# A change to a kernel

A Trainium2 kernel in Tile. Each change is traced through the code before it is run; then its result is given, and at the end why.

## The inputs

The reference program's inputs, by name, type and shape:

~~~text
x: float32 [16, 112, 512]
ctx_2048: float32 [16, 375, 512]
mask_BxS2_bf1: bool [16, 375]
L0_xattn_Wq: float32 [512, 512]
L0_xattn_Wk: float32 [512, 512]
L0_xattn_Wv: float32 [512, 512]
L0_xattn_Wo: float32 [512, 512]
L0_xattn_ln_gamma: float32 [512]
L0_xattn_ln_beta: float32 [512]
L0_xattn_gate: float32 [1]
L1_xattn_ln1_w: float32 [512]
L1_xattn_ln1_b: float32 [512]
L1_xattn_ln2_w: float32 [512]
L1_xattn_ln2_b: float32 [512]
L1_xattn_maa_x: float32 [512]
L1_xattn_maa_w1: float32 [512, 160]
L1_xattn_maa_w2: float32 [5, 32, 512]
L1_xattn_maa_stack: float32 [1, 5, 512]
L1_xattn_time_decay: float32 [512]
L1_xattn_td_w1: float32 [512, 64]
L1_xattn_td_w2: float32 [64, 512]
L1_xattn_u: float32 [32, 16, 1]
L1_xattn_Wr: float32 [512, 512]
L1_xattn_Wk: float32 [512, 512]
L1_xattn_Wv: float32 [512, 512]
L1_xattn_Wg: float32 [512, 512]
L1_xattn_Wo: float32 [512, 512]
L1_xattn_gn_w: float32 [512]
L1_xattn_gn_b: float32 [512]
L1_xattn_ffn_maa_k: float32 [512]
L1_xattn_ffn_maa_r: float32 [512]
L1_xattn_Wfk: float32 [512, 512]
L1_xattn_Wfr: float32 [512, 512]
L1_xattn_Wfv: float32 [512, 512]
~~~

## The kernel

This version passes the check below.

~~~python
from contextlib import ExitStack
import concourse.bass as bass
import concourse.tile as tile
from concourse import mybir
from concourse._compat import with_exitstack
F32 = mybir.dt.float32
U8 = mybir.dt.uint8
AF = mybir.ActivationFunctionType
ALU = mybir.AluOpType
PSUM = bass.MemoryType.PSUM
P = 128
B, T, D, S = 16, 112, 512, 375
H0, HD = 16, 32
NC = D // P
SC, NSC = 125, 3
GB = 4
NG = B // GB
N = GB * T
NS = 16
HC = P // NS
DM, DD, NF = 32, 64, 5
EPS = 1e-5
BIG = 1e30
(R_G0, R_B0, R_W1, R_B1, R_W2, R_B2, R_MX, R_MS, R_TD, R_U, R_GW, R_GB, R_FK, R_FR, R_GATE) = (
    0, 1, 2, 3, 4, 5, 6, 7, 12, 13, 14, 15, 16, 17, 18)
NR = 19
C_ID, C_MEAN, C_GMEAN, C_GSUM, C_WIN, C_SEL = 0, 128, 256, 384, 512, 760
NCONST = C_SEL + NS * P
@with_exitstack
def xattn_rwkv_kernel(ctx: ExitStack, tc: tile.TileContext, ins: dict, out: bass.AP):
    nc = tc.nc
    keep = ctx.enter_context(tc.tile_pool(name="keep", bufs=1))
    consts = keep.tile([P, NCONST], F32, name="consts")
    vecs = keep.tile([P, NR, NC], F32, name="vecs")
    st01 = keep.tile([P, 2, NC, B], F32, name="st01")
    s0 = keep.tile([P, NC, NS, B], F32, name="s0")
    eps = keep.tile([P, 1], F32, name="eps")
    tgate = keep.tile([P, 1], F32, name="tgate")
    ident = consts[:, C_ID : C_ID + P]
    mean_w = consts[:, C_MEAN : C_MEAN + P]
    gmean_w = consts[:, C_GMEAN : C_GMEAN + P]
    gsum_w = consts[:, C_GSUM : C_GSUM + P]
    def vec(row, c):
        return vecs[:, row, c : c + 1]
    nc.sync.dma_start(consts, ins["consts"])
    nc.sync.dma_start(vecs, ins["vecs"])
    nc.vector.memset(eps, EPS)
    nc.scalar.activation(tgate, vec(R_GATE, 0), AF.Tanh)
    def weights(pool, name, engine):
        w = pool.tile([P, NC, D], F32, name=name)
        engine.dma_start(w, ins[name])
        return w
    xg = []
    for g in range(NG):
        xt = keep.tile([P, NC, N], F32, name=f"x_{g}")
        xg.append(xt)
    w1 = ctx.enter_context(tc.tile_pool(name="w1", bufs=1))
    late = {}
    with ExitStack() as c0:
        w0 = c0.enter_context(tc.tile_pool(name="w0", bufs=1))
        grp = c0.enter_context(tc.tile_pool(name="grp", bufs=1))
        ctxp = c0.enter_context(tc.tile_pool(name="ctxp", bufs=2))
        kvp = c0.enter_context(tc.tile_pool(name="kvp", bufs=2))
        hp = c0.enter_context(tc.tile_pool(name="hp", bufs=3))
        sm = c0.enter_context(tc.tile_pool(name="sm", bufs=3))
        ps_mm = c0.enter_context(tc.tile_pool(name="ps_mm", bufs=2, space=PSUM))
        ps_s = c0.enter_context(tc.tile_pool(name="ps_s", bufs=2, space=PSUM))
        ps_t = c0.enter_context(tc.tile_pool(name="ps_t", bufs=2, space=PSUM))
        ps_o = c0.enter_context(tc.tile_pool(name="ps_o", bufs=2, space=PSUM))
        def load_context(b):
            raw = ctxp.tile([SC, NSC, D], F32, tag="ctx", name=f"ctx_{b}")
            nc.sync.dma_start(raw, ins["ctx"][b].rearrange("(c p) d -> p c d", p=SC))
            return raw
        wq = weights(w0, "wq", nc.sync)
        nc.sync.dma_start(xg[0], ins["x"][:, :, 0:N])
        raws = {0: load_context(0)}
        wk = weights(w0, "wk", nc.sync)
        wv = weights(w0, "wv", nc.sync)
        mrow_u8 = w0.tile([T, B * S], U8, name="mrow_u8")
        nc.gpsimd.dma_start(mrow_u8, ins["mask_row"].partition_broadcast(T))
        mcol_u8 = w0.tile([SC, B * NSC], U8, name="mcol_u8")
        nc.gpsimd.dma_start(mcol_u8, ins["mask_col"])
        mcol = w0.tile([SC, B * NSC], F32, name="mcol")
        nc.vector.tensor_copy(mcol, mcol_u8)
        wo = weights(w0, "wo", nc.gpsimd)
        nc.gpsimd.dma_start(st01, ins["st01"])
        nc.gpsimd.dma_start(s0, ins["s0"])
        def normalise(b):
            raw = raws[b]
            st = sm.tile([SC, NSC, 6], F32, tag="st", name=f"st_{b}")
            mv = sm.tile([SC, NSC, 2], F32, tag="mv", name=f"mv_{b}")
            for c in range(NSC):
                nc.vector.bn_stats(st[:, c, :], raw[:, c, :])
                nc.vector.bn_aggr(mv[:, c, :], st[:, c, :])
            rs = sm.tile([SC, NSC], F32, tag="rs", name=f"rs_{b}")
            nc.scalar.activation(rs, mv[:, :, 1], AF.Sqrt, bias=eps[:SC])
            nc.vector.reciprocal(rs, rs)
            for c in range(NSC):
                nc.vector.tensor_scalar(
                    raw[:, c, :], raw[:, c, :], mv[:, c, 0:1], rs[:, c : c + 1],
                    ALU.subtract, ALU.mult,
                )
        def keys_values(b):
            raw = raws.pop(b)
            aT = ctxp.tile([P, NC, S], F32, tag="aT", name=f"aT_{b}", bufs=1)
            for k in range(NC):
                pt = ps_mm.tile([P, 512], F32, tag="mm", name=f"pa_{b}_{k}")
                for c in range(NSC):
                    nc.tensor.transpose(
                        pt[:, c * SC : (c + 1) * SC], raw[:, c, k * P : (k + 1) * P],
                        ident[:SC, :SC],
                    )
                nc.scalar.activation(
                    aT[:, k, :], pt[:, :S], AF.Identity, bias=vec(R_B0, k), scale=vec(R_G0, k)
                )
            kT = kvp.tile([P, NC, S], F32, tag="kT", name=f"kT_{b}")
            for m in range(NC):
                pk = ps_mm.tile([P, 512], F32, tag="mm", name=f"pk_{b}_{m}")
                for k in range(NC):
                    nc.tensor.matmul(
                        pk[:, :S], wk[:, k, m * P : (m + 1) * P], aT[:, k, :],
                        start=(k == 0), stop=(k == NC - 1),
                    )
                nc.scalar.copy(kT[:, m, :], pk[:, :S])
            v = kvp.tile([SC, NSC, H0, HD + 1], F32, tag="v", name=f"v_{b}")
            for c in range(NSC):
                pv = ps_mm.tile([SC, D], F32, tag="mm", name=f"pv_{b}_{c}")
                for k in range(NC):
                    nc.tensor.matmul(
                        pv, aT[:, k, c * SC : (c + 1) * SC], wv[:, k, :],
                        start=(k == 0), stop=(k == NC - 1),
                    )
                mc = mcol[:, b * NSC + c : b * NSC + c + 1]
                nc.vector.tensor_scalar(
                    v[:, c, :, 0:HD], pv.rearrange("p (h d) -> p h d", d=HD), mc, None, ALU.mult
                )
                nc.gpsimd.tensor_copy(v[:, c, :, HD], mc.broadcast_to([SC, H0]))
            return kT, v
        def queries(g):
            qT = grp.tile([P, NC, N], F32, tag="qT", name=f"qT_{g}")
            for m in range(NC):
                pq = ps_mm.tile([P, 512], F32, tag="mm", name=f"pq_{g}_{m}")
                for k in range(NC):
                    nc.tensor.matmul(
                        pq[:, :N], wq[:, k, m * P : (m + 1) * P], xg[g][:, k, :],
                        start=(k == 0), stop=(k == NC - 1),
                    )
                nc.scalar.activation(qT[:, m, :], pq[:, :N], AF.Copy, scale=-(HD ** -0.5))
            return qT
        def attention(b, qT, kT, v, oT):
            t0 = (b % GB) * T
            mb = hp.tile([T, S], F32, tag="mb", name=f"mb_{b}", bufs=2)
            nc.gpsimd.tensor_scalar(
                mb, mrow_u8[:, b * S : (b + 1) * S], -BIG, BIG, ALU.mult, ALU.add
            )
            o = kvp.tile([T, D], F32, tag="o", name=f"o_{b}")
            prob, probT, po = {}, {}, {}
            def scores(h):
                m, r = h // 4, 32 * (h % 4)
                pss = ps_s.tile([T, 512], F32, tag="s", name=f"ps_{b}_{h}")
                nc.tensor.matmul(
                    pss[:, :S], qT[r : r + HD, m, t0 : t0 + T], kT[r : r + HD, m, :],
                    start=True, stop=True,
                )
                sc = hp.tile([T, S], F32, tag="sc", name=f"sc_{b}_{h}")
                mn = sm.tile([T, 1], F32, tag="mn", name=f"mn_{b}_{h}")
                nc.vector.tensor_tensor_reduce(
                    sc, pss[:, :S], mb, 1.0, 3.0e38, ALU.add, ALU.min, mn
                )
                pr = hp.tile([T, S], F32, tag="pr", name=f"pr_{b}_{h}")
                nc.scalar.activation(pr, sc, AF.Exp, bias=mn, scale=-1.0)
                prob[h] = pr
            def transposed(h):
                pr = prob.pop(h)
                pt = ps_t.tile([SC, NSC, T], F32, tag="t", name=f"pt_{b}_{h}")
                for c in range(NSC):
                    nc.tensor.transpose(
                        pt[:, c, :], pr[:, c * SC : (c + 1) * SC], ident[:T, :T]
                    )
                prT = hp.tile([SC, NSC, T], F32, tag="prT", name=f"prT_{b}_{h}")
                nc.vector.tensor_copy(prT, pt)
                probT[h] = prT
            def outputs(h):
                prT = probT.pop(h)
                half, hh = h // 8, h % 8
                if hh == 0:
                    po[half] = ps_o.tile([T, 8, HD + 1], F32, tag="o", name=f"po_{b}_{half}")
                for c in range(NSC):
                    nc.tensor.matmul(
                        po[half][:, hh, :], prT[:, c, :], v[:, c, h, :],
                        start=(c == 0), stop=(c == NSC - 1),
                    )
                if hh == 7:
                    rd = sm.tile([T, 8], F32, tag="rd", name=f"rd_{b}_{half}")
                    nc.vector.reciprocal(rd, po[half][:, :, HD])
                    nc.vector.tensor_tensor(
                        o[:, half * 256 : (half + 1) * 256].rearrange("p (h d) -> p h d", d=HD),
                        po[half][:, :, 0:HD],
                        rd.unsqueeze(2).broadcast_to([T, 8, HD]),
                        ALU.mult,
                    )
            for i in range(H0 + 3):
                if i < H0:
                    scores(i)
                if 0 <= i - 2 < H0:
                    transposed(i - 2)
                if 0 <= i - 3 < H0:
                    outputs(i - 3)
            pt = ps_mm.tile([P, NC, T], F32, tag="mm", name=f"pot_{b}")
            for m in range(NC):
                nc.tensor.transpose(pt[:, m, :], o[:, m * P : (m + 1) * P], ident[:T, :T])
            nc.scalar.copy(oT[:, :, t0 : t0 + T], pt)
        def project(g, oT):
            for m in range(NC):
                pp = ps_mm.tile([P, 512], F32, tag="mm", name=f"pp_{g}_{m}")
                for k in range(NC):
                    nc.tensor.matmul(
                        pp[:, :N], wo[:, k, m * P : (m + 1) * P], oT[:, k, :],
                        start=(k == 0), stop=(k == NC - 1),
                    )
                nc.vector.scalar_tensor_tensor(
                    xg[g][:, m, :], pp[:, :N], tgate, xg[g][:, m, :], ALU.mult, ALU.add
                )
        normalise(0)
        for b in range(B):
            g = b // GB
            if b % GB == 0:
                qT = queries(g)
                oT = grp.tile([P, NC, N], F32, tag="oT", name=f"oT_{g}")
                if g + 1 < NG:
                    nc.sync.dma_start(xg[g + 1], ins["x"][:, :, (g + 1) * N : (g + 2) * N])
            if b + 1 < B:
                raws[b + 1] = load_context(b + 1)
                normalise(b + 1)
            kT, v = keys_values(b)
            attention(b, qT, kT, v, oT)
            if b % GB == GB - 1:
                project(g, oT)
            if b == 1:
                maa1 = w1.tile([P, NC, NF * DM], F32, name="maa1")
                nc.gpsimd.dma_start(maa1, ins["maa1"])
                maa2a = w1.tile([4 * DM, D], F32, name="maa2a")
                nc.gpsimd.dma_start(maa2a, ins["maa2"][0 : 4 * DM, :])
                maa2b = w1.tile([DM, D], F32, name="maa2b")
                nc.gpsimd.dma_start(maa2b, ins["maa2"][4 * DM : NF * DM, :])
                td1 = w1.tile([P, NC, DD], F32, name="td1")
                nc.gpsimd.dma_start(td1, ins["td1"])
                td2 = w1.tile([DD, D], F32, name="td2")
                nc.gpsimd.dma_start(td2, ins["td2"])
                for name in ("wk1", "wv1", "wr1", "wg1"):
                    late[name] = weights(w1, name, nc.gpsimd)
    w2 = ctx.enter_context(tc.tile_pool(name="w2", bufs=1))
    act = ctx.enter_context(tc.tile_pool(name="act", bufs=1))
    tmp = ctx.enter_context(tc.tile_pool(name="tmp", bufs=3))
    rec = ctx.enter_context(tc.tile_pool(name="rec", bufs=2))
    ps_mm = ctx.enter_context(tc.tile_pool(name="ps_mm1", bufs=3, space=PSUM))
    ps_b = ctx.enter_context(tc.tile_pool(name="ps_b", bufs=2, space=PSUM))
    ps_a = ctx.enter_context(tc.tile_pool(name="ps_a", bufs=1, space=PSUM))
    for name in ("wo1", "wfk", "wfr", "wfv"):
        late[name] = weights(w2, name, nc.sync)
    gn_w = lambda c: vec(R_GW, c)
    gn_b = lambda c: vec(R_GB, c)
    def mm_tile(name):
        return ps_mm.tile([P, N], F32, tag="mm", name=name)
    def inverse_std(var, name):
        r = tmp.tile([P, N], F32, tag="rstd", name=name, bufs=1)
        nc.scalar.activation(r, var, AF.Sqrt, bias=eps)
        nc.vector.reciprocal(r, r)
        return r
    def layer_norm(src, dst, sq, rw, rb, name):
        mean = mm_tile(f"{name}_mean")
        for c in range(NC):
            nc.tensor.matmul(mean, mean_w, src[:, c, :], start=(c == 0), stop=(c == NC - 1))
        nc.vector.tensor_tensor(
            dst, src, mean.unsqueeze(1).broadcast_to([P, NC, N]), ALU.subtract
        )
        var = mm_tile(f"{name}_var")
        for c in range(NC):
            nc.scalar.activation(sq[:, c, :], dst[:, c, :], AF.Square)
            nc.tensor.matmul(var, mean_w, sq[:, c, :], start=(c == 0), stop=(c == NC - 1))
        r = inverse_std(var, f"{name}_r")
        for c in range(NC):
            nc.vector.tensor_tensor(dst[:, c, :], dst[:, c, :], r, ALU.mult)
            nc.scalar.activation(
                dst[:, c, :], dst[:, c, :], AF.Identity, bias=vec(rb, c), scale=vec(rw, c)
            )
    def token_shift(a, dst, which, g):
        a3 = a.rearrange("p c (b t) -> p (c b) t", t=T)
        d3 = dst.rearrange("p c (b t) -> p (c b) t", t=T)
        nc.vector.tensor_tensor(
            d3[:, :, 1:T], a3[:, :, 0 : T - 1], a3[:, :, 1:T], ALU.subtract
        )
        nc.vector.tensor_tensor(
            dst.rearrange("p c (b t) -> p c b t", t=T)[:, :, :, 0],
            st01[:, which, :, g * GB : (g + 1) * GB],
            a.rearrange("p c (b t) -> p c b t", t=T)[:, :, :, 0],
            ALU.subtract,
        )
    def matmul4(w, m, rhs, name):
        ps = mm_tile(name)
        for k in range(NC):
            nc.tensor.matmul(
                ps, w[:, k, m * P : (m + 1) * P], rhs[:, k, :],
                start=(k == 0), stop=(k == NC - 1),
            )
        return ps
    def recurrence(g, c, kT, wT, vT, rT):
        k_c, w_c, v_c, r_c = kT[:, c, :], wT[:, c, :], vT[:, c, :], rT[:, c, :]
        ruk = tmp.tile([P, N], F32, tag="tmp", name=f"ruk_{g}_{c}")
        nc.vector.scalar_tensor_tensor(ruk, r_c, vec(R_U, c), k_c, ALU.mult, ALU.mult)
        p_ruk = mm_tile(f"pruk_{g}_{c}")
        nc.tensor.matmul(p_ruk, gsum_w, ruk, start=True, stop=True)
        own = tmp.tile([P, N], F32, tag="tmp", name=f"own_{g}_{c}")
        nc.vector.tensor_tensor(own, p_ruk, v_c, ALU.mult)
        acc = ps_a.tile([P, N], F32, tag="acc", name=f"acc_{g}_{c}")
        k_prev = k_c.rearrange("p (b t) -> p b t", t=T)[:, :, 0 : T - 1]
        pending = []
        def summed(j, st):
            for e in range(2):
                lo = C_WIN + (NS - 1 - (j + e)) * HC
                nc.tensor.matmul(
                    acc, consts[:, lo : lo + P], st[:, e, :],
                    start=(j + e == 0), stop=(j + e == NS - 1),
                )
        for j in range(0, NS, 2):
            vb = ps_b.tile([P, 2, 512], F32, tag="vb", name=f"vb_{g}_{c}_{j}")
            kv = rec.tile([P, 2, N], F32, tag="kv", name=f"kv_{g}_{c}_{j}")
            st = rec.tile([P, 2, N], F32, tag="st", name=f"st_{g}_{c}_{j}")
            kv4 = kv.rearrange("p e (b t) -> p e b t", t=T)
            nc.scalar.copy(kv4[:, :, :, 0], s0[:, c, j : j + 2, g * GB : (g + 1) * GB])
            for e in range(2):
                at = C_SEL + (j + e) * P
                nc.tensor.matmul(
                    vb[:, e, :N], consts[:, at : at + P], v_c, start=True, stop=True
                )
                nc.vector.tensor_tensor(
                    kv4[:, e, :, 1:T],
                    vb[:, e, :N].rearrange("p (b t) -> p b t", t=T)[:, :, 0 : T - 1],
                    k_prev,
                    ALU.mult,
                )
                nc.vector.tensor_tensor_scan(
                    st[:, e, :], w_c, kv[:, e, :], 0.0, ALU.mult, ALU.add
                )
            nc.gpsimd.tensor_tensor(
                st, st, r_c.unsqueeze(1).broadcast_to([P, 2, N]), ALU.mult
            )
            pending.append((j, st))
            if len(pending) > 1:
                summed(*pending.pop(0))
        summed(*pending.pop(0))
        nc.vector.tensor_tensor(k_c, acc, own, ALU.add)
    for g in range(NG):
        x = xg[g]
        xa = act.tile([P, NC, N], F32, tag="xa", name=f"xa_{g}")
        sx = act.tile([P, NC, N], F32, tag="sx", name=f"sx_{g}")
        mix = act.tile([P, NC, N], F32, tag="mix", name=f"sq_{g}")
        layer_norm(x, xa, mix, R_W1, R_B1, f"ln1_{g}")
        token_shift(xa, sx, 1, g)
        mix = act.tile([P, NC, N], F32, tag="mix", name=f"mx_{g}")
        for c in range(NC):
            nc.vector.scalar_tensor_tensor(
                mix[:, c, :], sx[:, c, :], vec(R_MX, c), xa[:, c, :], ALU.mult, ALU.add
            )
        th_a = tmp.tile([4 * DM, N], F32, tag="th_a", name=f"tha_{g}", bufs=1)
        th_b = tmp.tile([DM, N], F32, tag="th_b", name=f"thb_{g}", bufs=1)
        for lo, th in ((0, th_a), (4 * DM, th_b)):
            rows = th.shape[0]
            ps = mm_tile(f"pth_{g}_{lo}")
            for k in range(NC):
                nc.tensor.matmul(
                    ps[:rows, :], maa1[:, k, lo : lo + rows], mix[:, k, :],
                    start=(k == 0), stop=(k == NC - 1),
                )
            nc.scalar.activation(th, ps[:rows, :], AF.Tanh)
        def mixed(f):
            xm = act.tile([P, NC, N], F32, tag="mix", name=f"xm_{g}_{f}")
            for c in range(NC):
                ps = mm_tile(f"pxm_{g}_{f}_{c}")
                cols = slice(c * P, (c + 1) * P)
                if f < 4:
                    rows = slice(f * DM, (f + 1) * DM)
                    nc.tensor.matmul(ps, maa2a[rows, cols], th_a[rows, :], start=True, stop=True)
                else:
                    nc.tensor.matmul(ps, maa2b[:, cols], th_b, start=True, stop=True)
                nc.vector.scalar_tensor_tensor(
                    xm[:, c, :], ps, vec(R_MS + f, c), sx[:, c, :], ALU.add, ALU.mult
                )
                nc.gpsimd.tensor_tensor(xm[:, c, :], xm[:, c, :], xa[:, c, :], ALU.add)
            return xm
        def state_like(tag):
            return act.tile([P, NC, N], F32, tag=tag, name=f"{tag}_{g}")
        kT, wT, vT, rT, gT = (state_like(t) for t in ("k", "w", "v", "r", "g"))
        xm = mixed(0)
        for m in range(NC):
            nc.scalar.copy(kT[:, m, :], matmul4(late["wk1"], m, xm, f"pk1_{g}_{m}"))
        xm = mixed(1)
        pd = mm_tile(f"pd_{g}")
        for k in range(NC):
            nc.tensor.matmul(
                pd[:DD, :], td1[:, k, :], xm[:, k, :], start=(k == 0), stop=(k == NC - 1)
            )
        thd = tmp.tile([DD, N], F32, tag="tmp", name=f"thd_{g}")
        nc.scalar.activation(thd, pd[:DD, :], AF.Tanh)
        w4 = wT.rearrange("p c (b t) -> p c b t", t=T)
        nc.vector.memset(w4[:, :, :, 0], 0.0)
        for m in range(NC):
            pw = mm_tile(f"pw_{g}_{m}")
            nc.tensor.matmul(pw, td2[:, m * P : (m + 1) * P], thd, start=True, stop=True)
            ew = tmp.tile([P, N], F32, tag="tmp", name=f"ew_{g}_{m}")
            nc.scalar.activation(ew, pw, AF.Exp, bias=vec(R_TD, m))
            nc.scalar.activation(
                w4[:, m, :, 1:T],
                ew.rearrange("p (b t) -> p b t", t=T)[:, :, 0 : T - 1],
                AF.Exp, scale=-1.0,
            )
        xm = mixed(2)
        for m in range(NC):
            nc.scalar.copy(vT[:, m, :], matmul4(late["wv1"], m, xm, f"pv1_{g}_{m}"))
        xm = mixed(3)
        for m in range(NC):
            nc.scalar.copy(rT[:, m, :], matmul4(late["wr1"], m, xm, f"pr1_{g}_{m}"))
        xm = mixed(4)
        for m in range(NC):
            ps = matmul4(late["wg1"], m, xm, f"pg1_{g}_{m}")
            nc.scalar.activation(gT[:, m, :], ps, AF.Sigmoid)
            nc.vector.tensor_tensor(gT[:, m, :], ps, gT[:, m, :], ALU.mult)
        for c in range(NC):
            recurrence(g, c, kT, wT, vT, rT)
        oT = kT
        for c in range(NC):
            mean = mm_tile(f"gm_{g}_{c}")
            nc.tensor.matmul(mean, gmean_w, oT[:, c, :], start=True, stop=True)
            nc.vector.tensor_tensor(oT[:, c, :], oT[:, c, :], mean, ALU.subtract)
            sq = tmp.tile([P, N], F32, tag="tmp", name=f"gsq_{g}_{c}")
            nc.scalar.activation(sq, oT[:, c, :], AF.Square)
            var = mm_tile(f"gv_{g}_{c}")
            nc.tensor.matmul(var, gmean_w, sq, start=True, stop=True)
            r = inverse_std(var, f"gr_{g}_{c}")
            nc.vector.tensor_tensor(oT[:, c, :], oT[:, c, :], r, ALU.mult)
            nc.scalar.activation(
                oT[:, c, :], oT[:, c, :], AF.Identity, bias=gn_b(c), scale=gn_w(c)
            )
            nc.gpsimd.tensor_tensor(oT[:, c, :], oT[:, c, :], gT[:, c, :], ALU.mult)
        for m in range(NC):
            ps = matmul4(late["wo1"], m, oT, f"po1_{g}_{m}")
            nc.vector.tensor_tensor(x[:, m, :], ps, x[:, m, :], ALU.add)
        xc = act.tile([P, NC, N], F32, tag="xa", name=f"xc_{g}")
        sx2 = act.tile([P, NC, N], F32, tag="sx", name=f"sx2_{g}")
        mix = act.tile([P, NC, N], F32, tag="mix", name=f"sq2_{g}")
        layer_norm(x, xc, mix, R_W2, R_B2, f"ln2_{g}")
        token_shift(xc, sx2, 0, g)
        mixes = []
        for tag, row in (("mix", R_FK), ("v", R_FR)):
            xm = act.tile([P, NC, N], F32, tag=tag, name=f"xf_{g}_{row}")
            for c in range(NC):
                nc.vector.scalar_tensor_tensor(
                    xm[:, c, :], sx2[:, c, :], vec(row, c), xc[:, c, :], ALU.mult, ALU.add
                )
            mixes.append(xm)
        kk, rr = state_like("w"), state_like("r")
        for m in range(NC):
            nc.scalar.activation(
                kk[:, m, :], matmul4(late["wfk"], m, mixes[0], f"pfk_{g}_{m}"), AF.Relu
            )
            nc.gpsimd.tensor_tensor(kk[:, m, :], kk[:, m, :], kk[:, m, :], ALU.mult)
        for m in range(NC):
            nc.scalar.activation(
                rr[:, m, :], matmul4(late["wfr"], m, mixes[1], f"pfr_{g}_{m}"), AF.Sigmoid
            )
        for m in range(NC):
            ps = matmul4(late["wfv"], m, kk, f"pfv_{g}_{m}")
            nc.vector.tensor_tensor(rr[:, m, :], ps, rr[:, m, :], ALU.mult)
            nc.vector.tensor_tensor(x[:, m, :], x[:, m, :], rr[:, m, :], ALU.add)
            nc.sync.dma_start(out[:, m, g * N : (g + 1) * N], x[:, m, :])
def _constants():
    import numpy as np
    c = np.zeros((P, NCONST), np.float32)
    i = np.arange(P)
    by_i, by_j = i // NS, i % HC
    c[:, C_ID : C_ID + P] = np.eye(P, dtype=np.float32)
    c[:, C_MEAN : C_MEAN + P] = 1.0 / D
    c[:, C_GMEAN : C_GMEAN + P] = (by_j[:, None] == by_j[None, :]) / NS
    c[:, C_GSUM : C_GSUM + P] = by_i[:, None] == by_j[None, :]
    c[i, C_WIN + (NS - 1) * HC + by_i] = 1.0
    for j in range(NS):
        sel = (by_j[:, None] == by_i[None, :]) & (i[:, None] // HC == j)
        c[:, C_SEL + j * P : C_SEL + (j + 1) * P] = sel
    return c
def _layout(inp):
    import numpy as np
    a = {k: np.asarray(v) for k, v in inp.items()}
    L0, L1 = "L0_xattn_", "L1_xattn_"
    def chunks(m):
        return m.reshape(NC, P, -1).transpose(1, 0, 2)
    perm = np.arange(D).reshape(NC, HC, NS).transpose(0, 2, 1).reshape(-1)
    ctx, mask = a["ctx_2048"], a["mask_BxS2_bf1"].view(np.uint8)
    rows = [a[L0 + "ln_gamma"], a[L0 + "ln_beta"], a[L1 + "ln1_w"], a[L1 + "ln1_b"],
            a[L1 + "ln2_w"], a[L1 + "ln2_b"], a[L1 + "maa_x"], *a[L1 + "maa_stack"][0],
            a[L1 + "time_decay"], a[L1 + "u"].reshape(-1), a[L1 + "gn_w"][perm], a[L1 + "gn_b"][perm],
            a[L1 + "ffn_maa_k"], a[L1 + "ffn_maa_r"], np.repeat(a[L0 + "gate"], D)]
    d = {
        "consts": _constants(),
        "vecs": np.stack(rows).reshape(NR, NC, P).transpose(2, 0, 1),
        "x": chunks(a["x"].reshape(B * T, D).T),
        "ctx": ctx,
        "mask_row": mask.reshape(-1),
        "mask_col": mask.reshape(B, NSC, SC).transpose(2, 0, 1).reshape(SC, B * NSC),
        "st01": ctx[:, 0:2].reshape(B, 2, NC, P).transpose(3, 1, 2, 0),
        "s0": ctx[:, 2 : 2 + NS].reshape(B, NC, P, NS).transpose(2, 1, 3, 0),
        "maa1": chunks(a[L1 + "maa_w1"]),
        "maa2": a[L1 + "maa_w2"].reshape(NF * DM, D),
        "td1": chunks(a[L1 + "td_w1"]),
        "td2": a[L1 + "td_w2"],
    }
    for name, src in (("wq", L0 + "Wq"), ("wk", L0 + "Wk"), ("wv", L0 + "Wv"), ("wo", L0 + "Wo"),
                      ("wk1", L1 + "Wk"), ("wv1", L1 + "Wv"), ("wr1", L1 + "Wr"),
                      ("wg1", L1 + "Wg"), ("wo1", L1 + "Wo"), ("wfk", L1 + "Wfk"),
                      ("wfr", L1 + "Wfr"), ("wfv", L1 + "Wfv")):
        w = a[src].T
        if name in ("wv1", "wg1"):
            w = w[:, perm]
        elif name == "wo1":
            w = w[perm]
        d[name] = chunks(w)
    return {k: np.ascontiguousarray(v) for k, v in d.items()}
def kernel(**inputs):
    import numpy as np
    import concourse.bacc as bacc
    from concourse.bass_utils import run_bass_kernel_spmd
    nc = bacc.Bacc("TRN2", target_bir_lowering=False, num_devices=1)
    arrays, ins = {}, {}
    for name, a in _layout(inputs).items():
        arrays[f"in_{name}"] = a
        ins[name] = nc.dram_tensor(
            f"in_{name}", a.shape, mybir.dt.from_np(a.dtype), kind="ExternalInput"
        ).ap()
    out = nc.dram_tensor("out_0", (P, NC, B * T), F32, kind="ExternalOutput").ap()
    with tile.TileContext(nc) as tc:
        xattn_rwkv_kernel(tc, ins, out)
    r = run_bass_kernel_spmd(nc, [arrays], core_ids=[0])
    got = r.results[0]["out_0"]
    return np.ascontiguousarray(got.transpose(2, 1, 0).reshape(B, T, D))
~~~

## The check

Each version is built for the chip and then run in the instruction-level simulator with its race detector on. The run must end, and the outputs must be finite and agree with the reference within bounds. A version can fail by a data race, a semaphore race, a deadlock, NaN or inf, wrong values, a read of memory that it has not written, or a refusal by the build. The simulator fills memory that was never written with NaN and refuses most reads of bytes that still belong to an earlier tile. Tile gives a tile its slot at its first write; tiles of one tag take their slots in the order in which the code first writes them, while other ready work may be reordered; a deadlock over slots is found when the kernel is built.

## Change 1, to the kernel above

~~~diff
--- before.py
+++ after.py
@@ -25,7 +25,8 @@
     0, 1, 2, 3, 4, 5, 6, 7, 12, 13, 14, 15, 16, 17, 18)
 NR = 19
 C_ID, C_MEAN, C_GMEAN, C_GSUM, C_WIN, C_SEL = 0, 128, 256, 384, 512, 760
-NCONST = C_SEL + NS * P
+C_HEAD = C_SEL + NS * P
+NCONST = C_HEAD + NC * P
 @with_exitstack
 def xattn_rwkv_kernel(ctx: ExitStack, tc: tile.TileContext, ins: dict, out: bass.AP):
     nc = tc.nc
@@ -61,12 +62,11 @@
         grp = c0.enter_context(tc.tile_pool(name="grp", bufs=1))
         ctxp = c0.enter_context(tc.tile_pool(name="ctxp", bufs=2))
         kvp = c0.enter_context(tc.tile_pool(name="kvp", bufs=2))
-        hp = c0.enter_context(tc.tile_pool(name="hp", bufs=3))
+        hp = c0.enter_context(tc.tile_pool(name="hp", bufs=4))
         sm = c0.enter_context(tc.tile_pool(name="sm", bufs=3))
         ps_mm = c0.enter_context(tc.tile_pool(name="ps_mm", bufs=2, space=PSUM))
-        ps_s = c0.enter_context(tc.tile_pool(name="ps_s", bufs=2, space=PSUM))
+        ps_s = c0.enter_context(tc.tile_pool(name="ps_s", bufs=4, space=PSUM))
         ps_t = c0.enter_context(tc.tile_pool(name="ps_t", bufs=2, space=PSUM))
-        ps_o = c0.enter_context(tc.tile_pool(name="ps_o", bufs=2, space=PSUM))
         def load_context(b):
             raw = ctxp.tile([SC, NSC, D], F32, tag="ctx", name=f"ctx_{b}")
             nc.sync.dma_start(raw, ins["ctx"][b].rearrange("(c p) d -> p c d", p=SC))
@@ -78,13 +78,23 @@
         wv = weights(w0, "wv", nc.sync)
         mrow_u8 = w0.tile([T, B * S], U8, name="mrow_u8")
         nc.gpsimd.dma_start(mrow_u8, ins["mask_row"].partition_broadcast(T))
-        mcol_u8 = w0.tile([SC, B * NSC], U8, name="mcol_u8")
-        nc.gpsimd.dma_start(mcol_u8, ins["mask_col"])
-        mcol = w0.tile([SC, B * NSC], F32, name="mcol")
-        nc.vector.tensor_copy(mcol, mcol_u8)
         wo = weights(w0, "wo", nc.gpsimd)
         nc.gpsimd.dma_start(st01, ins["st01"])
         nc.gpsimd.dma_start(s0, ins["s0"])
+        def load_recurrent():
+            maa1 = w1.tile([P, NC, NF * DM], F32, name="maa1")
+            nc.gpsimd.dma_start(maa1, ins["maa1"])
+            maa2a = w1.tile([4 * DM, D], F32, name="maa2a")
+            nc.gpsimd.dma_start(maa2a, ins["maa2"][0 : 4 * DM, :])
+            maa2b = w1.tile([DM, D], F32, name="maa2b")
+            nc.gpsimd.dma_start(maa2b, ins["maa2"][4 * DM : NF * DM, :])
+            td1 = w1.tile([P, NC, DD], F32, name="td1")
+            nc.gpsimd.dma_start(td1, ins["td1"])
+            td2 = w1.tile([DD, D], F32, name="td2")
+            nc.gpsimd.dma_start(td2, ins["td2"])
+            late.update(maa1=maa1, maa2a=maa2a, maa2b=maa2b, td1=td1, td2=td2)
+            for name in ("wk1", "wv1"):
+                late[name] = weights(w1, name, nc.gpsimd)
         def normalise(b):
             raw = raws[b]
             st = sm.tile([SC, NSC, 6], F32, tag="st", name=f"st_{b}")
@@ -100,10 +110,11 @@
                     raw[:, c, :], raw[:, c, :], mv[:, c, 0:1], rs[:, c : c + 1],
                     ALU.subtract, ALU.mult,
                 )
-        def keys_values(b):
+        kTs, vs, qTs, oTs = {}, {}, {}, {}
+        def context_units(b):
             raw = raws.pop(b)
             aT = ctxp.tile([P, NC, S], F32, tag="aT", name=f"aT_{b}", bufs=1)
-            for k in range(NC):
+            def turn(k):
                 pt = ps_mm.tile([P, 512], F32, tag="mm", name=f"pa_{b}_{k}")
                 for c in range(NSC):
                     nc.tensor.transpose(
@@ -113,8 +124,9 @@
                 nc.scalar.activation(
                     aT[:, k, :], pt[:, :S], AF.Identity, bias=vec(R_B0, k), scale=vec(R_G0, k)
                 )
-            kT = kvp.tile([P, NC, S], F32, tag="kT", name=f"kT_{b}")
-            for m in range(NC):
+            kTs[b] = kT = kvp.tile([P, NC, S], F32, tag="kT", name=f"kT_{b}")
+            vs[b] = v = kvp.tile([SC, NSC, D], F32, tag="v", name=f"v_{b}")
+            def key(m):
                 pk = ps_mm.tile([P, 512], F32, tag="mm", name=f"pk_{b}_{m}")
                 for k in range(NC):
                     nc.tensor.matmul(
@@ -122,23 +134,25 @@
                         start=(k == 0), stop=(k == NC - 1),
                     )
                 nc.scalar.copy(kT[:, m, :], pk[:, :S])
-            v = kvp.tile([SC, NSC, H0, HD + 1], F32, tag="v", name=f"v_{b}")
-            for c in range(NSC):
+            def value(c):
                 pv = ps_mm.tile([SC, D], F32, tag="mm", name=f"pv_{b}_{c}")
                 for k in range(NC):
                     nc.tensor.matmul(
                         pv, aT[:, k, c * SC : (c + 1) * SC], wv[:, k, :],
                         start=(k == 0), stop=(k == NC - 1),
                     )
-                mc = mcol[:, b * NSC + c : b * NSC + c + 1]
-                nc.vector.tensor_scalar(
-                    v[:, c, :, 0:HD], pv.rearrange("p (h d) -> p h d", d=HD), mc, None, ALU.mult
-                )
-                nc.gpsimd.tensor_copy(v[:, c, :, HD], mc.broadcast_to([SC, H0]))
-            return kT, v
-        def queries(g):
-            qT = grp.tile([P, NC, N], F32, tag="qT", name=f"qT_{g}")
-            for m in range(NC):
+                nc.scalar.copy(v[:, c, :], pv)
+            def turn2(k):
+                turn(k)
+                turn(k + 1)
+            return (
+                [lambda k=k: turn2(k) for k in (0, 2)]
+                + [lambda m=m: key(m) for m in range(NC)]
+                + [lambda c=c: value(c) for c in range(NSC)]
+            )
+        def query_units(g):
+            qTs[g] = qT = grp.tile([P, NC, N], F32, tag="qT", name=f"qT_{g}", bufs=2)
+            def query(m):
                 pq = ps_mm.tile([P, 512], F32, tag="mm", name=f"pq_{g}_{m}")
                 for k in range(NC):
                     nc.tensor.matmul(
@@ -146,72 +160,10 @@
                         start=(k == 0), stop=(k == NC - 1),
                     )
                 nc.scalar.activation(qT[:, m, :], pq[:, :N], AF.Copy, scale=-(HD ** -0.5))
-            return qT
-        def attention(b, qT, kT, v, oT):
-            t0 = (b % GB) * T
-            mb = hp.tile([T, S], F32, tag="mb", name=f"mb_{b}", bufs=2)
-            nc.gpsimd.tensor_scalar(
-                mb, mrow_u8[:, b * S : (b + 1) * S], -BIG, BIG, ALU.mult, ALU.add
-            )
-            o = kvp.tile([T, D], F32, tag="o", name=f"o_{b}")
-            prob, probT, po = {}, {}, {}
-            def scores(h):
-                m, r = h // 4, 32 * (h % 4)
-                pss = ps_s.tile([T, 512], F32, tag="s", name=f"ps_{b}_{h}")
-                nc.tensor.matmul(
-                    pss[:, :S], qT[r : r + HD, m, t0 : t0 + T], kT[r : r + HD, m, :],
-                    start=True, stop=True,
-                )
-                sc = hp.tile([T, S], F32, tag="sc", name=f"sc_{b}_{h}")
-                mn = sm.tile([T, 1], F32, tag="mn", name=f"mn_{b}_{h}")
-                nc.vector.tensor_tensor_reduce(
-                    sc, pss[:, :S], mb, 1.0, 3.0e38, ALU.add, ALU.min, mn
-                )
-                pr = hp.tile([T, S], F32, tag="pr", name=f"pr_{b}_{h}")
-                nc.scalar.activation(pr, sc, AF.Exp, bias=mn, scale=-1.0)
-                prob[h] = pr
-            def transposed(h):
-                pr = prob.pop(h)
-                pt = ps_t.tile([SC, NSC, T], F32, tag="t", name=f"pt_{b}_{h}")
-                for c in range(NSC):
-                    nc.tensor.transpose(
-                        pt[:, c, :], pr[:, c * SC : (c + 1) * SC], ident[:T, :T]
-                    )
-                prT = hp.tile([SC, NSC, T], F32, tag="prT", name=f"prT_{b}_{h}")
-                nc.vector.tensor_copy(prT, pt)
-                probT[h] = prT
-            def outputs(h):
-                prT = probT.pop(h)
-                half, hh = h // 8, h % 8
-                if hh == 0:
-                    po[half] = ps_o.tile([T, 8, HD + 1], F32, tag="o", name=f"po_{b}_{half}")
-                for c in range(NSC):
-                    nc.tensor.matmul(
-                        po[half][:, hh, :], prT[:, c, :], v[:, c, h, :],
-                        start=(c == 0), stop=(c == NSC - 1),
-                    )
-                if hh == 7:
-                    rd = sm.tile([T, 8], F32, tag="rd", name=f"rd_{b}_{half}")
-                    nc.vector.reciprocal(rd, po[half][:, :, HD])
-                    nc.vector.tensor_tensor(
-                        o[:, half * 256 : (half + 1) * 256].rearrange("p (h d) -> p h d", d=HD),
-                        po[half][:, :, 0:HD],
-                        rd.unsqueeze(2).broadcast_to([T, 8, HD]),
-                        ALU.mult,
-                    )
-            for i in range(H0 + 3):
-                if i < H0:
-                    scores(i)
-                if 0 <= i - 2 < H0:
-                    transposed(i - 2)
-                if 0 <= i - 3 < H0:
-                    outputs(i - 3)
-            pt = ps_mm.tile([P, NC, T], F32, tag="mm", name=f"pot_{b}")
-            for m in range(NC):
-                nc.tensor.transpose(pt[:, m, :], o[:, m * P : (m + 1) * P], ident[:T, :T])
-            nc.scalar.copy(oT[:, :, t0 : t0 + T], pt)
-        def project(g, oT):
-            for m in range(NC):
+            return [lambda m=m: query(m) for m in range(NC)]
+        def project_units(g):
+            oT = oTs.pop(g)
+            def project(m):
                 pp = ps_mm.tile([P, 512], F32, tag="mm", name=f"pp_{g}_{m}")
                 for k in range(NC):
                     nc.tensor.matmul(
@@ -221,34 +173,129 @@
                 nc.vector.scalar_tensor_tensor(
                     xg[g][:, m, :], pp[:, :N], tgate, xg[g][:, m, :], ALU.mult, ALU.add
                 )
+            return [lambda m=m: project(m) for m in range(NC)]
+        masks, dens, mns = {}, {}, {}
+        def scores(b, m):
+            if m == 0:
+                masks[b] = mb = hp.tile([T, S], F32, tag="mb", name=f"mb_{b}", bufs=2)
+                nc.gpsimd.tensor_scalar(
+                    mb, mrow_u8[:, b * S : (b + 1) * S], -BIG, BIG, ALU.mult, ALU.add
+                )
+                mns[b] = sm.tile([T, H0], F32, tag="mn", name=f"mn_{b}")
+                dens[b] = sm.tile([T, H0], F32, tag="den", name=f"den_{b}", bufs=2)
+            qT, kT, mb, t0 = qTs[b // GB], kTs[b], masks[b], (b % GB) * T
+            pss = []
+            for hh in range(4):
+                r = HD * hh
+                ps = ps_s.tile([T, 512], F32, tag="s", name=f"ps_{b}_{m}_{hh}")
+                nc.tensor.matmul(
+                    ps[:, :S], qT[r : r + HD, m, t0 : t0 + T], kT[r : r + HD, m, :],
+                    start=True, stop=True,
+                )
+                pss.append(ps)
+            prs = []
+            for hh in range(4):
+                h = 4 * m + hh
+                sc = hp.tile([T, S], F32, tag="sc", name=f"sc_{b}_{h}")
+                mn = mns[b][:, h : h + 1]
+                nc.vector.tensor_tensor_reduce(
+                    sc, pss[hh][:, :S], mb, 1.0, 3.0e38, ALU.add, ALU.min, mn
+                )
+                pr = hp.tile([T, S], F32, tag="pr", name=f"pr_{b}_{h}", bufs=8)
+                nc.scalar.activation(
+                    pr, sc, AF.Exp, bias=mn, scale=-1.0, accum_out=dens[b][:, h : h + 1]
+                )
+                prs.append(pr)
+            return prs
+        def transposed(b, m, c, prs):
+            pt = ps_t.tile([SC, 4, T], F32, tag="t", name=f"pt_{b}_{m}_{c}")
+            for hh in range(4):
+                nc.tensor.transpose(
+                    pt[:, hh, :], prs[hh][:, c * SC : (c + 1) * SC], ident[:T, :T]
+                )
+            prT = hp.tile([SC, 4, T], F32, tag="prT", name=f"prT_{b}_{m}_{c}")
+            nc.vector.tensor_copy(prT, pt)
+            return prT
+        def outputs(b, m, prTs, oR):
+            po = ps_mm.tile([P, T], F32, tag="mm", name=f"po_{b}_{m}")
+            v = vs[b]
+            for c in range(NSC):
+                for hh in range(4):
+                    lo = (4 * m + hh) * HD
+                    nc.tensor.matmul(
+                        po[hh * HD : (hh + 1) * HD, :], v[:, c, lo : lo + HD], prTs[c][:, hh, :],
+                        start=(c == 0), stop=(c == NSC - 1),
+                    )
+            nc.scalar.copy(oR[:, m, :], po)
+        def divide(b, oR):
+            rden = sm.tile([T, H0], F32, tag="rden", name=f"rden_{b}", bufs=2)
+            nan = sm.tile([T, H0], F32, tag="nan", name=f"nan_{b}", bufs=2)
+            nc.gpsimd.tensor_scalar(nan, mns.pop(b), 1e9, 0.0, ALU.mult, ALU.mult)
+            nc.vector.tensor_tensor(rden, dens.pop(b), nan, ALU.add)
+            nc.vector.reciprocal(rden, rden)
+            pd = ps_mm.tile([P, NC, T], F32, tag="mm", name=f"pden_{b}")
+            nc.tensor.transpose(pd[:H0, 0, :], rden, ident[:T, :T])
+            rdT = sm.tile([H0, T], F32, tag="rdT", name=f"rdT_{b}", bufs=2)
+            nc.vector.tensor_copy(rdT, pd[:H0, 0, :])
+            pb = ps_mm.tile([P, NC, T], F32, tag="mm", name=f"pbc_{b}")
+            for m in range(NC):
+                nc.tensor.matmul(
+                    pb[:, m, :], consts[:H0, C_HEAD + m * P : C_HEAD + (m + 1) * P], rdT,
+                    start=True, stop=True,
+                )
+            t0 = (b % GB) * T
+            nc.vector.tensor_tensor(oTs[b // GB][:, :, t0 : t0 + T], pb, oR, ALU.mult)
         normalise(0)
-        for b in range(B):
-            g = b // GB
-            if b % GB == 0:
-                qT = queries(g)
-                oT = grp.tile([P, NC, N], F32, tag="oT", name=f"oT_{g}")
-                if g + 1 < NG:
-                    nc.sync.dma_start(xg[g + 1], ins["x"][:, :, (g + 1) * N : (g + 2) * N])
-            if b + 1 < B:
-                raws[b + 1] = load_context(b + 1)
-                normalise(b + 1)
-            kT, v = keys_values(b)
-            attention(b, qT, kT, v, oT)
-            if b % GB == GB - 1:
-                project(g, oT)
-            if b == 1:
-                maa1 = w1.tile([P, NC, NF * DM], F32, name="maa1")
-                nc.gpsimd.dma_start(maa1, ins["maa1"])
-                maa2a = w1.tile([4 * DM, D], F32, name="maa2a")
-                nc.gpsimd.dma_start(maa2a, ins["maa2"][0 : 4 * DM, :])
-                maa2b = w1.tile([DM, D], F32, name="maa2b")
-                nc.gpsimd.dma_start(maa2b, ins["maa2"][4 * DM : NF * DM, :])
-                td1 = w1.tile([P, NC, DD], F32, name="td1")
-                nc.gpsimd.dma_start(td1, ins["td1"])
-                td2 = w1.tile([DD, D], F32, name="td2")
-                nc.gpsimd.dma_start(td2, ins["td2"])
-                for name in ("wk1", "wv1", "wr1", "wg1"):
-                    late[name] = weights(w1, name, nc.gpsimd)
+        for unit in query_units(0) + context_units(0):
+            unit()
+        units, before, oR = [], None, None
+        for i in range(NC * B + 1):
+            b, m = divmod(i, NC)
+            if i < NC * B:
+                if m == 0:
+                    g = b // GB
+                    if b % GB == 0:
+                        oTs[g] = grp.tile([P, NC, N], F32, tag="oT", name=f"oT_{g}")
+                        if g + 1 < NG:
+                            nc.sync.dma_start(xg[g + 1], ins["x"][:, :, (g + 1) * N : (g + 2) * N])
+                    if b + 1 < B:
+                        raws[b + 1] = load_context(b + 1)
+                        normalise(b + 1)
+                        units += context_units(b + 1)
+                        if (b + 1) % GB == 0:
+                            units += query_units(g + 1)
+                    if b == 1:
+                        load_recurrent()
+                prs = scores(b, m)
+            todo = -(-len(units) // (NC - m)) if i < NC * B else len(units)
+            mine, units = units[:todo], units[todo:]
+            mine = mine + [None] * (3 - len(mine))
+            if mine[0]:
+                mine[0]()
+            if before:
+                bb, bm, bprs = before
+                if bm == 0:
+                    oR = kvp.tile([P, NC, T], F32, tag="oR", name=f"oR_{bb}")
+                prTs = [transposed(bb, bm, 0, bprs), transposed(bb, bm, 1, bprs)]
+                if mine[1]:
+                    mine[1]()
+                prTs.append(transposed(bb, bm, 2, bprs))
+                if mine[2]:
+                    mine[2]()
+                outputs(bb, bm, prTs, oR)
+                for unit in mine[3:]:
+                    unit()
+                if bm == NC - 1:
+                    divide(bb, oR)
+                    if bb % GB == GB - 1:
+                        units += project_units(bb // GB)
+            else:
+                for unit in mine[1:]:
+                    if unit:
+                        unit()
+            before = (b, m, prs) if i < NC * B else None
+        for unit in units:
+            unit()
     w2 = ctx.enter_context(tc.tile_pool(name="w2", bufs=1))
     act = ctx.enter_context(tc.tile_pool(name="act", bufs=1))
     tmp = ctx.enter_context(tc.tile_pool(name="tmp", bufs=3))
@@ -256,7 +303,7 @@
     ps_mm = ctx.enter_context(tc.tile_pool(name="ps_mm1", bufs=3, space=PSUM))
     ps_b = ctx.enter_context(tc.tile_pool(name="ps_b", bufs=2, space=PSUM))
     ps_a = ctx.enter_context(tc.tile_pool(name="ps_a", bufs=1, space=PSUM))
-    for name in ("wo1", "wfk", "wfr", "wfv"):
+    for name in ("wr1", "wg1", "wo1", "wfk", "wfr", "wfv"):
         late[name] = weights(w2, name, nc.sync)
     gn_w = lambda c: vec(R_GW, c)
     gn_b = lambda c: vec(R_GB, c)
@@ -369,7 +416,7 @@
             ps = mm_tile(f"pth_{g}_{lo}")
             for k in range(NC):
                 nc.tensor.matmul(
-                    ps[:rows, :], maa1[:, k, lo : lo + rows], mix[:, k, :],
+                    ps[:rows, :], late["maa1"][:, k, lo : lo + rows], mix[:, k, :],
                     start=(k == 0), stop=(k == NC - 1),
                 )
             nc.scalar.activation(th, ps[:rows, :], AF.Tanh)
@@ -380,9 +427,9 @@
                 cols = slice(c * P, (c + 1) * P)
                 if f < 4:
                     rows = slice(f * DM, (f + 1) * DM)
-                    nc.tensor.matmul(ps, maa2a[rows, cols], th_a[rows, :], start=True, stop=True)
+                    nc.tensor.matmul(ps, late["maa2a"][rows, cols], th_a[rows, :], start=True, stop=True)
                 else:
-                    nc.tensor.matmul(ps, maa2b[:, cols], th_b, start=True, stop=True)
+                    nc.tensor.matmul(ps, late["maa2b"][:, cols], th_b, start=True, stop=True)
                 nc.vector.scalar_tensor_tensor(
                     xm[:, c, :], ps, vec(R_MS + f, c), sx[:, c, :], ALU.add, ALU.mult
                 )
@@ -398,7 +445,7 @@
         pd = mm_tile(f"pd_{g}")
         for k in range(NC):
             nc.tensor.matmul(
-                pd[:DD, :], td1[:, k, :], xm[:, k, :], start=(k == 0), stop=(k == NC - 1)
+                pd[:DD, :], late["td1"][:, k, :], xm[:, k, :], start=(k == 0), stop=(k == NC - 1)
             )
         thd = tmp.tile([DD, N], F32, tag="tmp", name=f"thd_{g}")
         nc.scalar.activation(thd, pd[:DD, :], AF.Tanh)
@@ -406,7 +453,7 @@
         nc.vector.memset(w4[:, :, :, 0], 0.0)
         for m in range(NC):
             pw = mm_tile(f"pw_{g}_{m}")
-            nc.tensor.matmul(pw, td2[:, m * P : (m + 1) * P], thd, start=True, stop=True)
+            nc.tensor.matmul(pw, late["td2"][:, m * P : (m + 1) * P], thd, start=True, stop=True)
             ew = tmp.tile([P, N], F32, tag="tmp", name=f"ew_{g}_{m}")
             nc.scalar.activation(ew, pw, AF.Exp, bias=vec(R_TD, m))
             nc.scalar.activation(
@@ -486,6 +533,8 @@
     for j in range(NS):
         sel = (by_j[:, None] == by_i[None, :]) & (i[:, None] // HC == j)
         c[:, C_SEL + j * P : C_SEL + (j + 1) * P] = sel
+    for h in range(H0):
+        c[h, C_HEAD + h * HD : C_HEAD + (h + 1) * HD] = 1.0
     return c
 def _layout(inp):
     import numpy as np
@@ -505,7 +554,6 @@
         "x": chunks(a["x"].reshape(B * T, D).T),
         "ctx": ctx,
         "mask_row": mask.reshape(-1),
-        "mask_col": mask.reshape(B, NSC, SC).transpose(2, 0, 1).reshape(SC, B * NSC),
         "st01": ctx[:, 0:2].reshape(B, 2, NC, P).transpose(3, 1, 2, 0),
         "s0": ctx[:, 2 : 2 + NS].reshape(B, NC, P, NS).transpose(2, 1, 3, 0),
         "maa1": chunks(a[L1 + "maa_w1"]),
~~~

### Trace

1. Hunks in order.
- Constants: `C_HEAD` = 2808, `NCONST` = 3320.
- Pools: `hp` bufs 4, `ps_s` bufs 4, `ps_o` gone.
- `mcol` and its DMA go; `load_recurrent` now makes the `w1` tiles and puts them in `late`, with only wk1 and wv1 as large weights.
- `keys_values` becomes `context_units`; `v` is [125,3,512] without a ones column.
- `queries` becomes `query_units` (qT bufs=2); `project` becomes `project_units`.
- New `scores`, `transposed`, `outputs` and `divide`; tags pr (8), prT, mn, den, nan, rden, rdT, oR.
- The loop runs 65 trips with a one-group lag. wr1 and wg1 move to `w2`. `late[...]` names are read in the second phase; `_constants` gains head rows; `mask_col` goes.

2. PSUM banks. The first phase has `ps_mm` 2 + `ps_s` 4 + `ps_t` 2 = 8. Largest tiles: `ps_mm` 512·4 = 2048 bytes (`pd`/`pb` 4·112·4 = 1792), `pt` 1792, scores 2048. Each fits one bank, and all eight are used exactly.

3. SBUF, first phase, bytes per partition with 32-byte padding.
- keep: 13280 + 320 + 512 + 4096 + 64 + 4·7168 = 46944.
- w1: 2560 + 3·2048 + 512 + 2·8192 = 25600.
- w0: 4·8192 + 6016 = 38784.
- grp: 3·7168 = 21504.
- ctxp: 2·6144 + 6016 = 18304.
- kvp: 2·6016 + 2·6144 + 2·1792 = 27904.
- hp: 2·1504 + 4·1504 + 8·1504 + 4·1792 = 28224.
- sm: 288 + 96 + 96 + 192 + 128·3 + 896 = 1952.
- The sum is 209216. The Trainium skill's SBUF page gives about 208 KiB usable, 212992. It fits with 3776 to spare.
- Second phase: 46944 + 25600 + six weights 49152 + act 57344 + tmp 10752 + rec 14336 = 204128, which also fits.

4. Unit schedule. Trip i=0: `context_units(1)` gives 9 units, so `todo` = ceil(9/4) = 3; then 6/3 = 2, 4/2 = 2, 2/1 = 2. At m=3 `todo` equals all remaining units, so context b+1 is complete before `scores(b+1, 0)`. Trip 12 (b=3): 9 + 4 query units = 13, run as 4, 3, 3, 3. qT_1 is written before trip 16 reads it, and xg[1] was loaded at trip 0.

5. Does project of group 0 run before oT_1 takes the single oT slot? Trip 16 runs three units, then `divide(3)`, then appends four project units: 6 + 4 = 10. Trip 17 runs 4, trip 18 runs 3, trip 19 runs 3. `divide(4)`, the first writer of oT_1, is at trip 20. Every reader of oT_0 is written earlier, so no slot cycle arises. `oTs.pop(0)` comes after `divide(3)` used it.

6. Could v_{b+1} need v_{b-1}'s slot before `outputs(b-1, 3)`? That output is at trip (b,0). The units run there are two `turn2` and a `key` (with 13, a second `key`). `value` units are at positions 6 to 8, so they run on later trips. kT_{b+1} follows `scores(b-1,3)`. aT_{b+1} follows the `value` units of b, finished at (b-1,3). raw_{b+1}'s slot is freed by turns of b-1. All are earlier in the code.

7. Rotation of the small tiles. `pr`: each trip makes 4 in 8 slots; trip i reuses those of i-2, read by the transposes in trip i-1. `prT`: three per group in 4 slots; the second tile of the next group waits on the first of this one, whose reader `outputs` is already written. `ps_t`: the third transpose waits for the first `tensor_copy`, which waits only on a prT slot. `ps_s`: 4 score tiles are drained by 4 reduces needing `sc` slots, freed by the exps. `mn` (3), `den` (2) and `oR` (2) each have at most two live batches. No circular wait is found.

8. `outputs` interleaves four open groups in one bank: `po[hh * HD : (hh + 1) * HD, :]` with `start=(c == 0)`. Does the start for hh=1 wipe the bits of hh=0? The Trainium skill's PSUM page says `first_mm` clears the bank only on the 32-partition quadrants written. M=32 at 0, 32, 64, 96 is exactly one quadrant each, so the groups are independent. They are column tiles with the same full row span (K=125), and the skill allows column tiles to share a bank. `nc.scalar.copy(oR[:, m, :], po)` reads all 128 partitions, each written.

9. Row tiles in `scores`: r = 0, 32, 64, 96 write four separate `ps` tiles, hence separate banks. No two row tiles share a bank.

10. Operands. `transpose(pd[:H0, 0, :], rden, ident[:T, :T])`: [112,16] to [16,112]. Only those rows are read into `rdT`. `pb` has K=16 with `consts[:H0, ...]`; all four 112-column slices are written, and each start clears bits only, not data. The final multiply has one PSUM input and one SBUF input. `nan` on GpSimd reads SBUF only. `accum_out` is a [112,1] fp32 column; the ScalarE pages give an accumulator output summing along the free dimension.

11. Values. Head row h has ones at columns h·32 to h·32+31, so chunk m partition p gets head 4m + p//32, the same head that `lo = (4 * m + hh) * HD` places there. Is dropping the mask on v harmless? Masked entries have sc = 1e30, and exp(mn − 1e30) is 0, so numerator and denominator agree with the earlier ones. Unmasked entries have mb = −1e30 + 1e30 = 0.

12. Could `nan` inject NaN? For a row with an unmasked key, mn is of ordinary size; times 1e9 times 0 is 0. Only a wholly masked row (1e39 overflows to inf, times 0) gives NaN, and the earlier kernel gave 0·inf there too. On inputs where that kernel was finite, this adds zero.

13. Edges. Trip 64 has `mine = [None]*3`, runs the last group, `divide(15)`, then appends `project_units(3)`, which the closing loop runs. Trip 0 takes the `else` branch. `load_recurrent` runs at trip 4, so every `late` key that it sets exists before the second phase. wr1 and wg1 are DMAed in `w2` before use, after the closed pools' space is released.

14. Weighing. No certain fault is found. The riskiest new access is the four interleaved accumulations into one `po` bank, closed by the slice `po[hh * HD : (hh + 1) * HD, :]`, which keeps each in its own quadrant. Remaining doubt is the narrow SBUF margin and the builder's acceptance of the column position at 96. The forecast is a pass.

Verdict before the run: it passes the check (chance of passing: 80 in 100).

### Result

The version passed the check.

## Why change 1 passed

A near version was refused by the build:

~~~text
ValueError: Not enough space for pool "hp" with 27.5625 kb per partition, max_allocated=0 in MemoryType.SB. There was 9.5 kb per partition left
  Pool allocated at kernel.py:65
  line 585, in kernel: xattn_rwkv_kernel(tc, ins, out)
~~~

From that version to this one (the hunks that bear on the fault; 5 others are left out):

~~~diff
--- before.py
+++ after.py
@@ -94,5 +94,5 @@
             nc.gpsimd.dma_start(td2, ins["td2"])
             late.update(maa1=maa1, maa2a=maa2a, maa2b=maa2b, td1=td1, td2=td2)
-            for name in ("wk1", "wv1", "wr1", "wg1"):
+            for name in ("wk1", "wv1"):
                 late[name] = weights(w1, name, nc.gpsimd)
         def normalise(b):
@@ -253,5 +256,5 @@
                     g = b // GB
                     if b % GB == 0:
-                        oTs[g] = grp.tile([P, NC, N], F32, tag="oT", name=f"oT_{g}", bufs=2)
+                        oTs[g] = grp.tile([P, NC, N], F32, tag="oT", name=f"oT_{g}")
                         if g + 1 < NG:
                             nc.sync.dma_start(xg[g + 1], ins["x"][:, :, (g + 1) * N : (g + 2) * N])
@@ -301,5 +304,5 @@
     ps_b = ctx.enter_context(tc.tile_pool(name="ps_b", bufs=2, space=PSUM))
     ps_a = ctx.enter_context(tc.tile_pool(name="ps_a", bufs=1, space=PSUM))
-    for name in ("wo1", "wfk", "wfr", "wfv"):
+    for name in ("wr1", "wg1", "wo1", "wfk", "wfr", "wfv"):
         late[name] = weights(w2, name, nc.sync)
     gn_w = lambda c: vec(R_GW, c)
~~~

The place at issue is first-phase SBUF, where all pools opened before and in `c0` coexist. Recounted with 32-byte padding, the pools opened before `hp` come to 46944 + 26112 + 38784 + 21504 + 18304 + 27904 = 179552 bytes per partition. `hp` adds 28224 and `sm` 1952, so the total is 209728.

The near version loaded `("wk1", "wv1", "wr1", "wg1")` into `w1` (16384 bytes more) and gave oT `bufs=2` (7168 more). That made 203104 before `hp`. The message says `hp` needs 27.5625 kb (28224, the same count) and 9.5 kb (9728) was left: 18496 short.

Neither edit alone would have been enough: 9728 + 16384 = 26112 and 9728 + 7168 = 16896, both under 28224. Together they leave 33280, so `sm` ends with 3104 free.

Two lines keep it right: `for name in ("wk1", "wv1"):`, with wr1 and wg1 moved to `w2` after `c0` closes, and oT at the pool's single buffer. One oT slot suffices because `project_units(0)` is finished by trip 19 and `divide(4)`, the first writer of oT_1, is at trip 20.

The rule, that open pools must fit together in a partition, comes from the message.

The trace in hindsight. The forecast was right. Step 3 decided it, with step 5 showing why one oT slot suffices. Step 3 has false numbers. Its w1 line counts 512 bytes for `td1`, but `td1 = w1.tile([P, NC, DD], F32, name="td1")` takes 4·64·4 = 1024, so w1 is 26112, the first phase 209728 and the second phase 204640, not 25600, 209216 and 204128. "It fits with 3776 to spare" rests on that slip and also takes 212992 as the limit. The message implies 203104 + 9728 = 212832, so the spare is 3104. The skill page says only about 208 KiB; the message is 160 bytes tighter, and what takes those bytes is not printed. Its other pool sums recount correctly.

The result settles, for the build and simulator, the SBUF margin and the column position at 96 left open in step 14. The near version was refused before running, so nothing is shown of its values, and no chip run is shown.

To carry over. When a change adds buffers or moves weights to an earlier load, add up in bytes every pool open at once. Before cutting a tag to one buffer, check that its last reader is written before the next tile's first write.
